# A change to a kernel

A Trainium2 kernel in raw Bass. Each change is traced through the code before it is run; then its result is given, and at the end why.

## The inputs

From the reference program:

~~~python
kernel_name = 'mk_xattn_ffn_d2_seqx_r4_64bb9f'
~~~

The reference program's inputs, by name, type and shape:

~~~text
x: float32 [8, 256, 512]
ctx_2048: float32 [8, 256, 512]
L0_xattn_wq: float32 [512, 2048]
L0_xattn_wk: float32 [512, 512]
L0_xattn_wv: float32 [512, 512]
L0_xattn_wo: float32 [2048, 512]
L0_xattn_wk_ctx: float32 [512, 512]
L0_xattn_wv_ctx: float32 [512, 512]
L0_xattn_q_norm_w: float32 [128]
L0_xattn_k_norm_w: float32 [128]
L0_ffn_w1: float32 [2048, 512]
L0_ffn_w2: float32 [512, 2048]
L1_xattn_W_qkv: float32 [1536, 512]
L1_xattn_W_o: float32 [512, 512]
L1_xattn_beta_q: float32 []
L1_xattn_beta_k: float32 []
L1_xattn_gate: float32 []
L1_xattn_log_tau: float32 []
L1_ffn_w_gate: float32 [2048, 512]
L1_ffn_w_up: float32 [2048, 512]
L1_ffn_w_down: float32 [512, 2048]
L1_ffn_ln_weight: float32 [2048]
~~~

## The kernel

This version passes the check below. Parts that the changes do not touch are left out, as marked.

~~~python
from contextlib import ExitStack
import numpy as np
import concourse.bass as bass
from concourse import mybir
F32 = mybir.dt.float32
F32R = mybir.dt.float32r
BF16 = mybir.dt.bfloat16
F16 = mybir.dt.float16
ALU = mybir.AluOpType
ACT = mybir.ActivationFunctionType
AX = mybir.AxisListType.X
NB = 8
NT = 16
D = 512
DH = 128
FF = 2048
SCALE = float(1.0 / np.sqrt(128))
TOPK = 54
MAGIC = 1536.0
MASK = -float(2.0 ** 126)
class Lane:
    def __init__(self, eng, name, sem):
        self.e = eng
        self.name = name
        self.sem = sem
        self.n = 0
        self.seen = {}
    def wait(self, *tokens):
        for t in tokens:
            if t is not None and self.seen.get(t[0], 0) < t[2]:
                self.seen[t[0]] = t[2]
                self.e.wait_ge(t[1], t[2])
    def sig(self, ins):
        self.n += 1
        ins.then_inc(self.sem, 1)
        return (self.name, self.sem, self.n)
class Slot:
    def __init__(self, name, sem):
        self.name = name
        self.sem = sem
        self.n = 0
    def go(self, lane, out, in_):
        self.n += 16
        lane.e.dma_start(out, in_).then_inc(self.sem, 16)
        return (self.name, self.sem, self.n)
def block_kernel(nc, a, out):
    with ExitStack() as top:
        sem = lambda n: top.enter_context(nc.semaphore(n))
        V = Lane(nc.vector, "v", sem("s_v"))
        A = Lane(nc.scalar, "a", sem("s_a"))
        G = Lane(nc.gpsimd, "g", sem("s_g"))
        P = Lane(nc.tensor, "p", sem("s_p"))
        S = Lane(nc.sync, "s", sem("s_s"))
        slot = lambda n: Slot(n, sem("d_" + n))
        ot_dram = nc.dram_tensor("ot_scratch", (NT, 4, 128, 2, 512), F32, kind="Internal").ap()
        x2_dram = nc.dram_tensor("x2_scratch", (NT, 128, D), F32, kind="Internal").ap()
        def sb(stack, name, shape, dt):
            return stack.enter_context(nc.sbuf_tensor(name, shape, dt))
        banks = [top.enter_context(nc.psum_tensor(f"bank{i}", [128, 512], F32)) for i in range(4)]
        quad = top.enter_context(nc.psum_tensor("quad", [128, 4, 512], F32))
        idf = sb(top, "idf", [128, 128], F32)
        idb = sb(top, "idb", [128, 128], BF16)
        idh = sb(top, "idh", [128, 128], F16)
# ... lines 64 to 72 left out
        def everyone(*tokens):
            for lane in (V, A, G, P, S):
                lane.wait(*tokens)
        everyone(t_id, t_const)
        def split(raw, hi, lo, ready, hi_on):
            if hi_on == "a":
                A.wait(*ready)
                t = A.sig(nc.scalar.copy(hi, raw))
            else:
                V.wait(*ready)
                t = V.sig(nc.vector.tensor_copy(hi, raw))
            V.wait(t, *ready)
            u = V.sig(nc.vector.tensor_tensor(lo, raw, hi.bitcast(F32), ALU.subtract))
            return t, u
        def rstd_of(var_eps, rs):
            return G.sig(nc.gpsimd.tensor_tensor(rs, var_eps, half[:, 0:var_eps.shape[1]], ALU.pow))
        def attention():
# ... lines 90 to 136 left out
            PT = [sb(st, f"PT{j}", [128, 2, 512], F32R) for j in range(2)]
            OT = [sb(st, f"OT{j}", [128, 512], F32R) for j in range(2)]
# ... lines 139 to 186 left out
            def ln_b(b, t):
                j = 4 * b + 2 + t
                x = stg[:, j % 2, :]
                V.wait(ev["ln rs", j])
                ev["ln", j] = V.sig(nc.vector.tensor_scalar(x, x, mv[:, 2 * t:2 * t + 1], rs[:, t:t + 1],
                                                            ALU.subtract, ALU.mult))
# ... lines 193 to 388 left out
            NBLK = 8 * NB
# ... lines 390 to 464 left out
        def here(*more):
            return [(x.name, x.sem, x.n) for x in (P, V, A, G)] + list(more)
# ... lines 467 to 486 left out
        def quantise(x, amax, col, xh, ready):
            V.wait(*ready)
            V.wait(V.sig(nc.vector.tensor_scalar(col[:, 0:1], amax, 1e-5, None, ALU.max)))
            V.wait(V.sig(nc.vector.reciprocal(col[:, 1:2], col[:, 0:1])))
            V.wait(V.sig(nc.vector.tensor_scalar(col[:, 2:3], col[:, 1:2], 127.0, None, ALU.mult)))
            return V.sig(nc.vector.tensor_scalar(xh, x, col[:, 2:3], MAGIC, ALU.mult, ALU.add))
# ... lines 493 to 497 left out
            gam = sb(st, "gam", [128, 2, 8], F32)
# ... lines 499 to 522 left out
            xn = sb(st, "xn", [128, 512], F32)
            xh = sb(st, "xh", [128, 512], F16)
# ... lines 525 to 527 left out
            hh = sb(st, "hh", [128, 2048], F16)
            hT = sb(st, "hT", [128, 2048], BF16)
            cl = sb(st, "cl", [128, 2, 32], F32)
# ... lines 531 to 536 left out
            def loads(n):
                if n >= NT:
                    return
                S.wait(ev.get(("out", n - 3)))
                ev["x", n] = d_x[n % 3].go(S, xr[:, n % 3, :], a["x"][n])
                for g in range(4):
                    c = 4 * n + g
                    S.wait(ev.get(("y mm", c - 6)))
                    ev["ot", c] = d_ot[c % 6].go(S, ot[:, c % 6].bitcast(F32), ot_dram[n, g])
# ... lines 546 to 609 left out
                ev["hh", n] = V.sig(nc.vector.tensor_scalar(hh[:], vq[:], MAGIC, None, ALU.add))
# ... lines 611 to 623 left out
            def down(n):
                c = cl[:, n % 2, :]
                P.wait(ev["hT", n], ev.get(("x2", n - 1)))
                for k in range(16):
                    m = nc.tensor.matmul(bM[:], hT[:, k * 128:k * 128 + 128], w2[:, k * 512:k * 512 + 512],
                                         start=(k == 0), stop=(k == 15))
                ev["down", n] = P.sig(m)
                V.wait(ev["down", n])
                x = xr[:, n % 3, :]
                ev["x2", n] = V.sig(nc.vector.scalar_tensor_tensor(x, bM[:], c[:, 23:24], x, ALU.mult, ALU.add))
                S.wait(ev["x2", n])
                ev["out", n] = d_o[n % 3].go(S, x2_dram[n], x)
# ... lines 636 to 655 left out
        def layer1(start):
# ... lines 657 to 663 left out
            co = sb(st, "co", [128, 16], F32)
# ... lines 665 to 701 left out
            lnw = sb(st, "lnw", [128, 2048], F32)
            xs = sb(st, "xs", [128, 2, 2, 512], F32)
            x3 = sb(st, "x3", [128, 2, 2, 512], F32)
            cn = sb(st, "cn", [128, 2, 2, 512], F32)
            kT = [sb(st, f"akT{j}", [128, 4, 256], F32R) for j in range(2)]
            vv = [sb(st, f"avv{j}", [128, 2, 512], F32R) for j in range(2)]
            xn = sb(st, "axn", [128, 512], F32)
            xT = [sb(st, f"axT{j}", [128, 4, 256], F32R) for j in range(2)]
            qT = [sb(st, f"aqT{j}", [128, 4, 256], F32R) for j in range(2)]
            oT = qT
            pT = [sb(st, f"apT{j}", [128, 2, 256], F32R) for j in range(2)]
            sc = sb(st, "sc", [128, 2, 256], F32)
            wk = sb(st, "wk", [128, 256], F32)
            pm = sb(st, "pm", [128, 2, 256], F32)
            fn = sb(st, "fn", [128, 512], F32)
            xh = sb(st, "bxh", [128, 512], F16)
            xq = sb(st, "bxq", [128, 512], BF16)
            sg = sb(st, "sg", [128, 2, 512], F32)
            h = sb(st, "bh", [128, 2048], F32)
            hw = sb(st, "bhw", [128, 2048], F32)
            hh = sb(st, "bhh", [128, 2048], F16)
            hT = sb(st, "bhT", [128, 2048], BF16)
            cl = sb(st, "bcl", [128, 2, 2, 64], F32)
# ... lines 725 to 731 left out
            d_x = [slot("l_x0"), slot("l_x1"), slot("l_x2"), slot("l_x3")]
            d_o = [slot("l_o0"), slot("l_o1"), slot("l_o2"), slot("l_o3")]
            ev = {}
            fr = {"bT": None, "A0": None, "A1": None, "bM": None}
            def loads(b):
                for t in range(2):
                    n = 2 * b + t
                    S.wait(ev.get(("x3", n - 4)))
                    ev["x", n] = d_x[n % 4].go(S, xs[:, b % 2, t, :], x2_dram[n])
            def ctx(b):
                for c, (src, dst) in enumerate((("ctxT", kT), ("ctx", vv))):
                    for t in range(2):
                        S.wait(ev.get(("cn free", c, t)))
                        tl = d_c[2 * c + t].go(S, cn[:, c, t, :], a[src][2 * b + t])
                        if c == 0:
                            r = cn[:, 0, t, :].rearrange("p (k n) -> p k n", k=4)
                            d0, d1 = (dst[j][:, :, t * 128:t * 128 + 128] for j in range(2))
                            prior = ev.get(("s done", b - 1))
                        else:
                            r = cn[:, 1, t, :]
                            d0, d1 = (dst[j][:, t, :] for j in range(2))
                            prior = ev.get(("o mm", b - 1))
                        _, u = split(r, d0, d1, [tl, prior], "v")
                        ev["cn free", c, t] = ev["ctx", b] = u
            def stats(n, x, ready, c):
                V.wait(*ready)
                V.wait(V.sig(nc.vector.bn_stats(c[:, 0:6], x)))
                V.wait(V.sig(nc.vector.bn_aggr(c[:, 6:8], c[:, 0:6])))
                G.wait(V.sig(nc.vector.tensor_scalar(c[:, 8:9], c[:, 7:8], 1e-5, None, ALU.add)))
                return rstd_of(c[:, 8:9], c[:, 9:10])
            def xa(b):
                for t in range(2):
                    n = 2 * b + t
                    c = cl[:, b % 2, t, :]
                    x = xs[:, b % 2, t, :]
                    V.wait(stats(n, x, [ev["x", n]], c), ev.get("xn free"))
                    tn = V.sig(nc.vector.tensor_scalar(xn[:], x, c[:, 6:7], c[:, 9:10], ALU.subtract, ALU.mult))
                    P.wait(tn, fr["bT"])
                    for k in range(4):
                        m = nc.tensor.transpose(bT[:, k * 128:k * 128 + 128], xn[:, k * 128:k * 128 + 128], idf[:])
                    tp = P.sig(m)
                    ev["xn free"] = tp
                    s = slice(t * 128, t * 128 + 128)
                    _, u = split(bT[:].rearrange("p (k n) -> p k n", k=4), xT[0][:, :, s], xT[1][:, :, s],
                                 [tp, ev.get(("q mm", b - 1))], "a")
                    fr["bT"] = ev["xT", b] = u
            def xb(b):
                P.wait(ev["xT", b])
                for j in range(2):
                    P.wait(fr[f"A{j}"])
                    for mm in range(2):
                        m0 = (2 * j + mm) * 128
                        n = 0
                        for p, q in ((0, 0), (1, 0), (0, 1)):
                            for k in range(4):
                                m = nc.tensor.matmul(bA[j][:, mm * 256:mm * 256 + 256], wq[p][:, k, m0:m0 + 128],
                                                     xT[q][:, k, :], start=(n == 0), stop=(n == 11))
                                n += 1
                    tp = P.sig(m)
                    d = [qT[i][:, 2 * j:2 * j + 2, :] for i in range(2)]
                    _, u = split(bA[j][:].rearrange("p (m n) -> p m n", m=2), d[0], d[1],
                                 [tp, ev.get(("y mm", 2 * b - 1))], "a")
                    fr[f"A{j}"] = ev["qT", b] = u
                ev["q mm", b] = tp
            def xc(b, t):
                n = 2 * b + t
                c = cl[:, b % 2, t, :]
                P.wait(ev["qT", b], ev["ctx", b], fr[f"A{t}"])
                i = 0
                for p, q in ((0, 0), (1, 0), (0, 1)):
                    for k in range(4):
                        m = nc.tensor.matmul(bA[t][:, 0:256], qT[p][:, k, t * 128:t * 128 + 128], kT[q][:, k, :],
                                             start=(i == 0), stop=(i == 11))
                        i += 1
                tp = P.sig(m)
                ev["s mm", n] = tp
                if t:
                    ev["s done", b] = tp
                s = sc[:, t, :]
                V.wait(tp, ev.get(("exp", n - 2)))
                ts = V.sig(nc.vector.tensor_scalar(s, bA[t][:, 0:256], co[:, 11:12], None, ALU.mult))
                fr[f"A{t}"] = ts
                V.wait(ts)
                V.wait(V.sig(nc.vector.max(c[:, 16:24], s)))
                ts = V.sig(nc.vector.tensor_scalar(s, s, c[:, 16:17], None, ALU.subtract))
                A.wait(ts, ev.get(("pm", n - 2)), ev.get(("p turn", b - 1)))
                te = A.sig(nc.scalar.activation(pm[:, t, :], s, ACT.Exp))
                ev["exp", n] = te
                V.wait(ts)
                src = s
                for r in range(7):
                    V.wait(V.sig(nc.vector.max(c[:, 24:32], src)))
                    if r < 6:
                        V.wait(V.sig(nc.vector.match_replace(wk[:], c[:, 24:32], src, -3.0e38)))
                        src = wk[:]
                thr = c[:, 24 + (TOPK - 49):25 + (TOPK - 49)]
                V.wait(te)
                V.wait(V.sig(nc.vector.scalar_tensor_tensor(pm[:, t, :], s, thr, pm[:, t, :], ALU.is_ge, ALU.mult,
                                                            accum_out=c[:, 32:33])))
                V.wait(V.sig(nc.vector.reciprocal(c[:, 33:34], c[:, 32:33])))
                ev["pm", n] = V.sig(nc.vector.tensor_scalar(pm[:, t, :], pm[:, t, :], c[:, 33:34], None, ALU.mult))
            def xd(b):
                P.wait(ev["pm", 2 * b], ev["pm", 2 * b + 1], fr["bT"])
                for k in range(2):
                    for t in range(2):
                        o = k * 256 + t * 128
                        m = nc.tensor.transpose(bT[:, o:o + 128], pm[:, t, k * 128:k * 128 + 128], idf[:])
                tp = P.sig(m)
                ev["p turn", b] = tp
                _, u = split(bT[:].rearrange("p (k n) -> p k n", k=2), pT[0][:], pT[1][:],
                             [tp, ev.get(("o mm", b - 1))], "a")
                fr["bT"] = ev["pT", b] = u
            def xe(b):
                P.wait(ev["pT", b])
                for j in range(2):
                    P.wait(fr[f"A{j}"])
                    for mm in range(2):
                        m0 = (2 * j + mm) * 128
                        n = 0
                        for p, q in ((0, 0), (1, 0), (0, 1)):
                            for k in range(2):
                                m = nc.tensor.matmul(bA[j][:, mm * 256:mm * 256 + 256], vv[p][:, k, m0:m0 + 128],
                                                     pT[q][:, k, :], start=(n == 0), stop=(n == 5))
                                n += 1
                    tp = P.sig(m)
                    d = [oT[i][:, 2 * j:2 * j + 2, :] for i in range(2)]
                    _, u = split(bA[j][:].rearrange("p (m n) -> p m n", m=2), d[0], d[1], [tp, ev["s done", b]], "a")
                    fr[f"A{j}"] = ev["oT", b] = u
                ev["o mm", b] = tp
            def xf(b, t):
                n = 2 * b + t
                P.wait(ev["oT", b], fr[f"A{t}"])
                i = 0
                for p, q in ((0, 0), (1, 0), (0, 1)):
                    for k in range(4):
                        m = nc.tensor.matmul(bA[t][:], oT[p][:, k, t * 128:t * 128 + 128], wo[q][:, k, :],
                                             start=(i == 0), stop=(i == 11))
                        i += 1
                tp = P.sig(m)
                ev["y mm", n] = tp
                V.wait(tp, ev.get(("out", n - 4)))
                fr[f"A{t}"] = ev["x3", n] = V.sig(nc.vector.tensor_tensor(x3[:, b % 2, t, :], bA[t][:],
                                                                          xs[:, b % 2, t, :], ALU.add))
            def fa(n):
                b, t = divmod(n, 2)
                c = cl[:, b % 2, t, :]
                x = x3[:, b % 2, t, :]
                V.wait(stats(n, x, [ev["x3", n]], c))
                V.wait(V.sig(nc.vector.tensor_scalar(fn[:], x, c[:, 6:7], c[:, 9:10], ALU.subtract, ALU.mult)))
                tm = V.sig(nc.vector.tensor_reduce(c[:, 10:11], fn[:], AX, ALU.max, apply_absolute_value=True))
                tq = quantise(fn[:], c[:, 10:11], c[:, 11:14], xh[:], [tm, ev.get(("xt", n - 1))])
                V.sig(nc.vector.tensor_scalar(c[:, 34:35], c[:, 11:12], 1.0 / 127, gam[:, 0, 0:1], ALU.mult, ALU.mult))
                ev["cg", n] = V.sig(nc.vector.tensor_scalar(c[:, 35:36], c[:, 11:12], 1.0 / 127, gam[:, 1, 0:1],
                                                            ALU.mult, ALU.mult))
                P.wait(tq, fr["bT"])
                bank = bT[:].bitcast(F16)
                for k in range(4):
                    m = nc.tensor.transpose(bank[:, k * 128:k * 128 + 128], xh[:, k * 128:k * 128 + 128], idh[:])
                tp = P.sig(m)
                ev["xt", n] = tp
                A.wait(tp, ev.get(("g mm", n - 1)))
                fr["bT"] = ev["xq", n] = A.sig(nc.scalar.activation(xq[:], bank[:, 0:512], ACT.Copy, bias=-MAGIC))
            def fb(n):
                b, t = divmod(n, 2)
                c = cl[:, b % 2, t, :]
                P.wait(ev["xq", n])
                for j in range(4):
                    u = 2 * (j % 2)
                    P.wait(ev.get(("gu", u)))
                    for w, o in ((wg, 0), (wu, 1)):
                        for k in range(4):
                            m = nc.tensor.matmul(quad[:, u + o, :], xq[:, k * 128:k * 128 + 128],
                                                 w[:, k * 2048 + j * 512:k * 2048 + j * 512 + 512],
                                                 start=(k == 0), stop=(k == 3))
                        tp = P.sig(m)
                        if o == 0:
                            A.wait(tp, ev["cg", n], ev.get(("gu", u)))
                            ta = A.sig(nc.scalar.activation(sg[:, j % 2, :], quad[:, u, :], ACT.Silu,
                                                            scale=c[:, 34:35]))
                    V.wait(tp, ta, ev.get(("ssq", n - 1)), ev.get(("hw", n - 1)))
                    ev["gu", u] = V.sig(nc.vector.scalar_tensor_tensor(h[:, j * 512:j * 512 + 512], quad[:, u + 1, :],
                                                                       c[:, 35:36], sg[:, j % 2, :], ALU.mult,
                                                                       ALU.mult))
                ev["g mm", n] = tp
                G.wait(ev["gu", 2], ev["gu", 0], ev.get(("hh", n - 1)), ev.get(("ssq", n - 1)))
                ev["hw", n] = G.sig(nc.gpsimd.tensor_tensor(hw[:], h[:], lnw[:], ALU.mult))
                A.wait(ev["gu", 2], ev["gu", 0], ev.get(("ht", n - 1)))
                ev["ssq", n] = A.sig(nc.scalar.activation(hh[:], h[:], ACT.Square, accum_out=c[:, 36:37]))
                V.wait(ev["ssq", n])
                V.wait(V.sig(nc.vector.tensor_scalar(c[:, 37:38], c[:, 36:37], 1.0 / 2048, 1e-6, ALU.mult, ALU.add)))
                G.wait((V.name, V.sem, V.n))
                ev["rms", n] = rstd_of(c[:, 37:38], c[:, 38:39])
            def fc(n):
                b, t = divmod(n, 2)
                c = cl[:, b % 2, t, :]
                V.wait(ev["rms", n], ev["hw", n])
                V.wait(V.sig(nc.vector.tensor_reduce(c[:, 39:40], hw[:], AX, ALU.max, apply_absolute_value=True)))
                V.wait(V.sig(nc.vector.tensor_scalar(c[:, 40:41], c[:, 39:40], c[:, 38:39], 1e-5, ALU.mult, ALU.max)))
                V.wait(V.sig(nc.vector.reciprocal(c[:, 41:42], c[:, 40:41])))
                V.sig(nc.vector.tensor_scalar(c[:, 43:44], c[:, 40:41], 1.0 / 127, gam[:, 2, 0:1], ALU.mult, ALU.mult))
                V.wait(V.sig(nc.vector.tensor_scalar(c[:, 42:43], c[:, 41:42], 127.0, c[:, 38:39], ALU.mult, ALU.mult)))
                ev["hh", n] = V.sig(nc.vector.tensor_scalar(hh[:], hw[:], c[:, 42:43], MAGIC, ALU.mult, ALU.add))
            def fd(n):
                b, t = divmod(n, 2)
                c = cl[:, b % 2, t, :]
                P.wait(ev["hh", n])
                bank = bT[:].bitcast(F16)
                for j in range(2):
                    P.wait(fr["bT"])
                    for k in range(8):
                        m = nc.tensor.transpose(bank[:, k * 128:k * 128 + 128],
                                                hh[:, (8 * j + k) * 128:(8 * j + k) * 128 + 128], idh[:])
                    tp = P.sig(m)
                    A.wait(tp, ev.get(("down", n - 1)))
                    fr["bT"] = A.sig(nc.scalar.activation(hT[:, j * 1024:j * 1024 + 1024], bank, ACT.Copy, bias=-MAGIC))
                ev["ht", n] = tp
                P.wait(fr["bT"], fr["bM"])
                for k in range(16):
                    m = nc.tensor.matmul(bM[:], hT[:, k * 128:k * 128 + 128], wd[:, k * 512:k * 512 + 512],
                                         start=(k == 0), stop=(k == 15))
                ev["down", n] = P.sig(m)
                V.wait(ev["down", n])
                x = x3[:, b % 2, t, :]
                fr["bM"] = V.sig(nc.vector.scalar_tensor_tensor(x, bM[:], c[:, 43:44], x, ALU.mult, ALU.add))
                S.wait(fr["bM"])
                ev["out", n] = d_o[n % 4].go(S, out[n], x)
            loads(0)
            for b in range(NB + 1):
                x_ = b < NB
                f_ = b >= 1
                n = 2 * (b - 1)
                if x_:
                    if b + 1 < NB:
                        loads(b + 1)
                    ctx(b)
                    xa(b)
                if f_:
                    fa(n)
                if x_:
                    xb(b)
                if f_:
                    fb(n)
                if x_:
                    xc(b, 0)
                    xc(b, 1)
                if f_:
                    fc(n)
                    fa(n + 1)
                    fd(n)
                    fb(n + 1)
                if x_:
                    xd(b)
                    xe(b)
                if f_:
                    fc(n + 1)
                    fd(n + 1)
                if x_:
                    xf(b, 0)
                    xf(b, 1)
            S.wait(*[ev["out", n] for n in range(NT - 4, NT)])
# ... lines 992 to 998 left out
def kernel(**inputs):
# ... lines 1000 to 1004 left out
    ctx = f["ctx_2048"].reshape(NT, 128, D)
    inv = (1.0 / np.float32(10000.0) ** (np.arange(0, 128, 2, dtype=np.float32) / np.float32(128))).astype(np.float32)
    fr = np.outer(np.arange(256, dtype=np.float32), inv).astype(np.float32)
# ... lines 1008 to 1012 left out
    row = lambda w: np.broadcast_to(w[None], (128, 128))
# ... lines 1014 to 1044 left out
    aps = {k[3:]: nc.dram_tensor(k, v.shape, mybir.dt.from_np(v.dtype), kind="ExternalInput").ap()
           for k, v in arrays.items()}
    out = nc.dram_tensor("out_0", (NT, 128, D), F32, kind="ExternalOutput").ap()
# ... lines 1048 to 1051 left out
~~~

## The check

Each version is built for the chip and then run in the instruction-level simulator with its race detector on. The run must end, and the outputs must be finite and agree with the reference within bounds. A version can fail by a data race, a semaphore race, a deadlock, NaN or inf, wrong values, a read of memory that it has not written, or a refusal by the build. The simulator fills memory that was never written with NaN and refuses most reads of bytes that still belong to an earlier tile. The race detector takes semaphore waits and drains, with what follows from them, as order. Queue order serves between TensorE's matmuls and transposes, except in the row-tile case below; on another engine it does not order a compute instruction's write after an earlier compute instruction's read, whatever the distance. It also counts as data races, when nothing orders them, two engines on one PSUM bank and 32-partition quadrant, reads included; two matmuls from different row tiles of one tiling mode into one bank and quadrant; and two Pool instructions in which different Q7 cores both read or both write the same 16 partitions, the cores being counted from each operand's start partition. A wait on an engine's compute instruction covers its earlier compute instructions. Most reads of SBUF or PSUM bytes last written under another tensor's name are refused, padding included.

## Change 1, to the kernel above

~~~diff
--- before.py
+++ after.py
@@ -700,18 +700,17 @@
                                                  ALU.mult, ALU.mult))
             V.wait(t_co)
             lnw = sb(st, "lnw", [128, 2048], F32)
-            xs = sb(st, "xs", [128, 2, 2, 512], F32)
-            x3 = sb(st, "x3", [128, 2, 2, 512], F32)
+            xs = sb(st, "xs", [128, 5, 2, 512], F32)
             cn = sb(st, "cn", [128, 2, 2, 512], F32)
             kT = [sb(st, f"akT{j}", [128, 4, 256], F32R) for j in range(2)]
             vv = [sb(st, f"avv{j}", [128, 2, 512], F32R) for j in range(2)]
-            xn = sb(st, "axn", [128, 512], F32)
+            xn = sb(st, "axn", [128, 2, 512], F32)
             xT = [sb(st, f"axT{j}", [128, 4, 256], F32R) for j in range(2)]
             qT = [sb(st, f"aqT{j}", [128, 4, 256], F32R) for j in range(2)]
-            oT = qT
+            oT = [sb(st, f"aoT{j}", [128, 4, 256], F32R) for j in range(2)]
             pT = [sb(st, f"apT{j}", [128, 2, 256], F32R) for j in range(2)]
             sc = sb(st, "sc", [128, 2, 256], F32)
-            wk = sb(st, "wk", [128, 256], F32)
+            wk = sb(st, "wk", [128, 2, 256], F32)
             pm = sb(st, "pm", [128, 2, 256], F32)
             fn = sb(st, "fn", [128, 512], F32)
             xh = sb(st, "bxh", [128, 512], F16)
@@ -719,9 +718,10 @@
             sg = sb(st, "sg", [128, 2, 512], F32)
             h = sb(st, "bh", [128, 2048], F32)
             hw = sb(st, "bhw", [128, 2048], F32)
+            junk = sb(st, "junk", [128, 512], BF16)
             hh = sb(st, "bhh", [128, 2048], F16)
             hT = sb(st, "bhT", [128, 2048], BF16)
-            cl = sb(st, "bcl", [128, 2, 2, 64], F32)
+            cl = sb(st, "bcl", [128, 5, 2, 64], F32)
             bA = [banks[0], banks[1]]
             bM, bT = banks[2], banks[3]
             d_l = slot("l_ln")
@@ -729,52 +729,94 @@
             V.wait(t_ln)
             G.wait(t_ln)
             d_c = [slot("l_c0"), slot("l_c1"), slot("l_c2"), slot("l_c3")]
-            d_x = [slot("l_x0"), slot("l_x1"), slot("l_x2"), slot("l_x3")]
-            d_o = [slot("l_o0"), slot("l_o1"), slot("l_o2"), slot("l_o3")]
+            d_x = [slot(f"l_x{j}") for j in range(10)]
+            d_o = [slot(f"l_o{j}") for j in range(10)]
             ev = {}
             fr = {"bT": None, "A0": None, "A1": None, "bM": None}
+            queues = {}
+            def start_q(key, gen):
+                queues[key] = gen
+            def pull(key):
+                if next(queues[key], "end") == "end":
+                    del queues[key]
+            def fill(count):
+                for _ in range(count):
+                    if not queues:
+                        return
+                    key = next(iter(queues))
+                    gen = queues.pop(key)
+                    if next(gen, "end") != "end":
+                        queues[key] = gen
+            def finish(key):
+                while key in queues:
+                    pull(key)
+                    other = [k for k in queues if k != key]
+                    if key in queues and other:
+                        k = other[0]
+                        gen = queues.pop(k)
+                        if next(gen, "end") != "end":
+                            queues[k] = gen
+            def col(n):
+                return cl[:, n // 2 % 5, n % 2, :]
+            def row(n):
+                return xs[:, n // 2 % 5, n % 2, :]
             def loads(b):
+                if b >= NB:
+                    return
                 for t in range(2):
                     n = 2 * b + t
-                    S.wait(ev.get(("x3", n - 4)))
-                    ev["x", n] = d_x[n % 4].go(S, xs[:, b % 2, t, :], x2_dram[n])
-            def ctx(b):
-                for c, (src, dst) in enumerate((("ctxT", kT), ("ctx", vv))):
-                    for t in range(2):
-                        S.wait(ev.get(("cn free", c, t)))
-                        tl = d_c[2 * c + t].go(S, cn[:, c, t, :], a[src][2 * b + t])
-                        if c == 0:
-                            r = cn[:, 0, t, :].rearrange("p (k n) -> p k n", k=4)
-                            d0, d1 = (dst[j][:, :, t * 128:t * 128 + 128] for j in range(2))
-                            prior = ev.get(("s done", b - 1))
-                        else:
-                            r = cn[:, 1, t, :]
-                            d0, d1 = (dst[j][:, t, :] for j in range(2))
-                            prior = ev.get(("o mm", b - 1))
-                        _, u = split(r, d0, d1, [tl, prior], "v")
-                        ev["cn free", c, t] = ev["ctx", b] = u
-            def stats(n, x, ready, c):
+                    S.wait(ev.get(("out", n - 10)))
+                    ev["x", n] = d_x[n % 10].go(S, row(n), x2_dram[n])
+            def ctx(b, c):
+                if b < 0 or b >= NB:
+                    return
+                src, dst = (("ctxT", kT), ("ctx", vv))[c]
+                for t in range(2):
+                    S.wait(ev.get(("cn free", c, t)))
+                    tl = d_c[2 * c + t].go(S, cn[:, c, t, :], a[src][2 * b + t])
+                    if c == 0:
+                        r = cn[:, 0, t, :].rearrange("p (k n) -> p k n", k=4)
+                        d0, d1 = (dst[j][:, :, t * 128:t * 128 + 128] for j in range(2))
+                        prior = ev.get(("s mm", 2 * b - 1))
+                    else:
+                        r = cn[:, 1, t, :]
+                        d0, d1 = (dst[j][:, t, :] for j in range(2))
+                        prior = ev.get(("o mm", b - 1))
+                    A.wait(tl, prior)
+                    th = A.sig(nc.scalar.copy(d0, r))
+                    G.wait(tl, th)
+                    u = G.sig(nc.gpsimd.tensor_tensor(d1, r, d0.bitcast(F32), ALU.subtract))
+                    ev["cn free", c, t] = ev["ctx", b, c] = u
+            def stats(x, ready, c):
                 V.wait(*ready)
-                V.wait(V.sig(nc.vector.bn_stats(c[:, 0:6], x)))
-                V.wait(V.sig(nc.vector.bn_aggr(c[:, 6:8], c[:, 0:6])))
+                t = V.sig(nc.vector.bn_stats(c[:, 0:6], x))
+                yield
+                V.wait(t)
+                t = V.sig(nc.vector.bn_aggr(c[:, 6:8], c[:, 0:6]))
+                yield
+                V.wait(t)
                 G.wait(V.sig(nc.vector.tensor_scalar(c[:, 8:9], c[:, 7:8], 1e-5, None, ALU.add)))
-                return rstd_of(c[:, 8:9], c[:, 9:10])
-            def xa(b):
-                for t in range(2):
-                    n = 2 * b + t
-                    c = cl[:, b % 2, t, :]
-                    x = xs[:, b % 2, t, :]
-                    V.wait(stats(n, x, [ev["x", n]], c), ev.get("xn free"))
-                    tn = V.sig(nc.vector.tensor_scalar(xn[:], x, c[:, 6:7], c[:, 9:10], ALU.subtract, ALU.mult))
-                    P.wait(tn, fr["bT"])
-                    for k in range(4):
-                        m = nc.tensor.transpose(bT[:, k * 128:k * 128 + 128], xn[:, k * 128:k * 128 + 128], idf[:])
-                    tp = P.sig(m)
-                    ev["xn free"] = tp
-                    s = slice(t * 128, t * 128 + 128)
-                    _, u = split(bT[:].rearrange("p (k n) -> p k n", k=4), xT[0][:, :, s], xT[1][:, :, s],
-                                 [tp, ev.get(("q mm", b - 1))], "a")
-                    fr["bT"] = ev["xT", b] = u
+                t = rstd_of(c[:, 8:9], c[:, 9:10])
+                yield
+                V.wait(t)
+            def xa(n):
+                c = col(n)
+                x = row(n)
+                yield from stats(x, [ev["x", n]], c)
+                V.wait(ev.get(("xn free", n - 2)))
+                ev["xn", n] = V.sig(nc.vector.tensor_scalar(xn[:, n % 2, :], x, c[:, 6:7], c[:, 9:10],
+                                                            ALU.subtract, ALU.mult))
+                yield
+            def xa_turn(n):
+                P.wait(ev["xn", n], fr["bT"])
+                for k in range(4):
+                    m = nc.tensor.transpose(bT[:, k * 128:k * 128 + 128], xn[:, n % 2, k * 128:k * 128 + 128], idf[:])
+                tp = P.sig(m)
+                ev["xn free", n] = tp
+                s = slice(n % 2 * 128, n % 2 * 128 + 128)
+                _, u = split(bT[:].rearrange("p (k n) -> p k n", k=4), xT[0][:, :, s], xT[1][:, :, s],
+                             [tp, ev.get(("q mm", n // 2 - 1))], "a")
+                fr["bT"] = ev["xT", n // 2] = u
             def xb(b):
                 P.wait(ev["xT", b])
                 for j in range(2):
@@ -790,46 +832,62 @@
                     tp = P.sig(m)
                     d = [qT[i][:, 2 * j:2 * j + 2, :] for i in range(2)]
                     _, u = split(bA[j][:].rearrange("p (m n) -> p m n", m=2), d[0], d[1],
-                                 [tp, ev.get(("y mm", 2 * b - 1))], "a")
+                                 [tp, ev.get(("s mm", 2 * b - 1))], "a")
                     fr[f"A{j}"] = ev["qT", b] = u
+                    fill(2)
                 ev["q mm", b] = tp
-            def xc(b, t):
-                n = 2 * b + t
-                c = cl[:, b % 2, t, :]
-                P.wait(ev["qT", b], ev["ctx", b], fr[f"A{t}"])
+            def xc(n):
+                b, t = divmod(n, 2)
+                P.wait(ev["qT", b], ev["ctx", b, 0], fr[f"A{t}"])
                 i = 0
                 for p, q in ((0, 0), (1, 0), (0, 1)):
                     for k in range(4):
                         m = nc.tensor.matmul(bA[t][:, 0:256], qT[p][:, k, t * 128:t * 128 + 128], kT[q][:, k, :],
                                              start=(i == 0), stop=(i == 11))
                         i += 1
-                tp = P.sig(m)
-                ev["s mm", n] = tp
-                if t:
-                    ev["s done", b] = tp
+                ev["s mm", n] = P.sig(m)
+                A.wait(ev["s mm", n], ev.get(("pm", n - 2)))
+                fr[f"A{t}"] = ev["sc", n] = A.sig(nc.scalar.activation(sc[:, t, :], bA[t][:, 0:256], ACT.Copy,
+                                                                       scale=co[:, 11:12]))
+            def topk(n):
+                t = n % 2
+                c = col(n)
                 s = sc[:, t, :]
-                V.wait(tp, ev.get(("exp", n - 2)))
-                ts = V.sig(nc.vector.tensor_scalar(s, bA[t][:, 0:256], co[:, 11:12], None, ALU.mult))
-                fr[f"A{t}"] = ts
-                V.wait(ts)
-                V.wait(V.sig(nc.vector.max(c[:, 16:24], s)))
-                ts = V.sig(nc.vector.tensor_scalar(s, s, c[:, 16:17], None, ALU.subtract))
-                A.wait(ts, ev.get(("pm", n - 2)), ev.get(("p turn", b - 1)))
-                te = A.sig(nc.scalar.activation(pm[:, t, :], s, ACT.Exp))
-                ev["exp", n] = te
-                V.wait(ts)
-                src = s
-                for r in range(7):
-                    V.wait(V.sig(nc.vector.max(c[:, 24:32], src)))
-                    if r < 6:
-                        V.wait(V.sig(nc.vector.match_replace(wk[:], c[:, 24:32], src, -3.0e38)))
-                        src = wk[:]
-                thr = c[:, 24 + (TOPK - 49):25 + (TOPK - 49)]
-                V.wait(te)
-                V.wait(V.sig(nc.vector.scalar_tensor_tensor(pm[:, t, :], s, thr, pm[:, t, :], ALU.is_ge, ALU.mult,
-                                                            accum_out=c[:, 32:33])))
-                V.wait(V.sig(nc.vector.reciprocal(c[:, 33:34], c[:, 32:33])))
-                ev["pm", n] = V.sig(nc.vector.tensor_scalar(pm[:, t, :], pm[:, t, :], c[:, 33:34], None, ALU.mult))
+                w = wk[:, t, :]
+                V.wait(ev["sc", n])
+                tm = V.sig(nc.vector.max(c[:, 16:24], s))
+                yield
+                V.wait(tm)
+                tn = V.sig(nc.vector.tensor_scalar(c[:, 32:33], c[:, 16:17], -1.0, None, ALU.mult))
+                A.wait(ev["sc", n], tn, ev.get(("p turn", n // 2 - 1)))
+                ev["exp", n] = A.sig(nc.scalar.activation(pm[:, t, :], s, ACT.Exp, bias=c[:, 32:33]))
+                yield
+                top, src = c[:, 16:24], s
+                for r in range(6):
+                    V.wait(tm)
+                    tm = V.sig(nc.vector.match_replace(w, top, src, -3.0e38))
+                    yield
+                    V.wait(tm)
+                    top, src = c[:, 24:32], w
+                    tm = V.sig(nc.vector.max(top, w))
+                    yield
+                V.wait(tm)
+                k = 24 + (TOPK - 49)
+                tm = V.sig(nc.vector.tensor_scalar(c[:, 33:34], c[:, k:k + 1], c[:, 16:17], None, ALU.subtract))
+                yield
+                V.wait(tm)
+                tm = V.sig(nc.vector.tensor_scalar(w, s, c[:, 16:17], c[:, 33:34], ALU.subtract, ALU.is_ge))
+                yield
+                V.wait(tm, ev["exp", n])
+                tm = V.sig(nc.vector.scalar_tensor_tensor(pm[:, t, :], w, 1.0, pm[:, t, :], ALU.mult, ALU.mult,
+                                                          accum_out=c[:, 34:35]))
+                yield
+                V.wait(tm)
+                tm = V.sig(nc.vector.reciprocal(c[:, 35:36], c[:, 34:35]))
+                yield
+                G.wait(tm)
+                ev["pm", n] = G.sig(nc.gpsimd.tensor_scalar(pm[:, t, :], pm[:, t, :], c[:, 35:36], 1.0,
+                                                            ALU.mult, ALU.mult))
             def xd(b):
                 P.wait(ev["pm", 2 * b], ev["pm", 2 * b + 1], fr["bT"])
                 for k in range(2):
@@ -842,7 +900,7 @@
                              [tp, ev.get(("o mm", b - 1))], "a")
                 fr["bT"] = ev["pT", b] = u
             def xe(b):
-                P.wait(ev["pT", b])
+                P.wait(ev["pT", b], ev["ctx", b, 1])
                 for j in range(2):
                     P.wait(fr[f"A{j}"])
                     for mm in range(2):
@@ -855,11 +913,13 @@
                                 n += 1
                     tp = P.sig(m)
                     d = [oT[i][:, 2 * j:2 * j + 2, :] for i in range(2)]
-                    _, u = split(bA[j][:].rearrange("p (m n) -> p m n", m=2), d[0], d[1], [tp, ev["s done", b]], "a")
+                    _, u = split(bA[j][:].rearrange("p (m n) -> p m n", m=2), d[0], d[1],
+                                 [tp, ev.get(("y mm", 2 * b - 1))], "a")
                     fr[f"A{j}"] = ev["oT", b] = u
+                    fill(1)
                 ev["o mm", b] = tp
-            def xf(b, t):
-                n = 2 * b + t
+            def xf(n):
+                b, t = divmod(n, 2)
                 P.wait(ev["oT", b], fr[f"A{t}"])
                 i = 0
                 for p, q in ((0, 0), (1, 0), (0, 1)):
@@ -869,21 +929,32 @@
                         i += 1
                 tp = P.sig(m)
                 ev["y mm", n] = tp
-                V.wait(tp, ev.get(("out", n - 4)))
-                fr[f"A{t}"] = ev["x3", n] = V.sig(nc.vector.tensor_tensor(x3[:, b % 2, t, :], bA[t][:],
-                                                                          xs[:, b % 2, t, :], ALU.add))
+                V.wait(tp)
+                fr[f"A{t}"] = ev["x3", n] = V.sig(nc.vector.tensor_tensor(row(n), bA[t][:], row(n), ALU.add))
             def fa(n):
-                b, t = divmod(n, 2)
-                c = cl[:, b % 2, t, :]
-                x = x3[:, b % 2, t, :]
-                V.wait(stats(n, x, [ev["x3", n]], c))
-                V.wait(V.sig(nc.vector.tensor_scalar(fn[:], x, c[:, 6:7], c[:, 9:10], ALU.subtract, ALU.mult)))
-                tm = V.sig(nc.vector.tensor_reduce(c[:, 10:11], fn[:], AX, ALU.max, apply_absolute_value=True))
-                tq = quantise(fn[:], c[:, 10:11], c[:, 11:14], xh[:], [tm, ev.get(("xt", n - 1))])
-                V.sig(nc.vector.tensor_scalar(c[:, 34:35], c[:, 11:12], 1.0 / 127, gam[:, 0, 0:1], ALU.mult, ALU.mult))
-                ev["cg", n] = V.sig(nc.vector.tensor_scalar(c[:, 35:36], c[:, 11:12], 1.0 / 127, gam[:, 1, 0:1],
+                c = col(n)
+                x = row(n)
+                yield from stats(x, [ev["x3", n]], c)
+                t = V.sig(nc.vector.tensor_scalar(fn[:], x, c[:, 6:7], c[:, 9:10], ALU.subtract, ALU.mult))
+                yield
+                V.wait(t)
+                t = V.sig(nc.vector.tensor_reduce(c[:, 10:11], fn[:], AX, ALU.max, apply_absolute_value=True))
+                yield
+                V.wait(t)
+                t = V.sig(nc.vector.tensor_scalar(c[:, 11:12], c[:, 10:11], 1e-5, None, ALU.max))
+                yield
+                V.wait(t)
+                t = V.sig(nc.vector.reciprocal(c[:, 12:13], c[:, 11:12]))
+                V.sig(nc.vector.tensor_scalar(c[:, 36:37], c[:, 11:12], 1.0 / 127, gam[:, 0, 0:1], ALU.mult, ALU.mult))
+                ev["cg", n] = V.sig(nc.vector.tensor_scalar(c[:, 37:38], c[:, 11:12], 1.0 / 127, gam[:, 1, 0:1],
                                                             ALU.mult, ALU.mult))
-                P.wait(tq, fr["bT"])
+                V.wait(t)
+                t = V.sig(nc.vector.tensor_scalar(c[:, 13:14], c[:, 12:13], 127.0, None, ALU.mult))
+                yield
+                V.wait(t, ev.get(("xt", n - 1)))
+                ev["xh", n] = V.sig(nc.vector.tensor_scalar(xh[:], fn[:], c[:, 13:14], MAGIC, ALU.mult, ALU.add))
+            def fa_turn(n):
+                P.wait(ev["xh", n], fr["bT"])
                 bank = bT[:].bitcast(F16)
                 for k in range(4):
                     m = nc.tensor.transpose(bank[:, k * 128:k * 128 + 128], xh[:, k * 128:k * 128 + 128], idh[:])
@@ -891,12 +962,14 @@
                 ev["xt", n] = tp
                 A.wait(tp, ev.get(("g mm", n - 1)))
                 fr["bT"] = ev["xq", n] = A.sig(nc.scalar.activation(xq[:], bank[:, 0:512], ACT.Copy, bias=-MAGIC))
-            def fb(n):
-                b, t = divmod(n, 2)
-                c = cl[:, b % 2, t, :]
+            def fb(n, hook, count):
+                c = col(n)
                 P.wait(ev["xq", n])
                 for j in range(4):
+                    if j in hook:
+                        hook[j]()
                     u = 2 * (j % 2)
+                    s = slice(j * 512, j * 512 + 512)
                     P.wait(ev.get(("gu", u)))
                     for w, o in ((wg, 0), (wu, 1)):
                         for k in range(4):
@@ -907,88 +980,146 @@
                         if o == 0:
                             A.wait(tp, ev["cg", n], ev.get(("gu", u)))
                             ta = A.sig(nc.scalar.activation(sg[:, j % 2, :], quad[:, u, :], ACT.Silu,
-                                                            scale=c[:, 34:35]))
-                    V.wait(tp, ta, ev.get(("ssq", n - 1)), ev.get(("hw", n - 1)))
-                    ev["gu", u] = V.sig(nc.vector.scalar_tensor_tensor(h[:, j * 512:j * 512 + 512], quad[:, u + 1, :],
-                                                                       c[:, 35:36], sg[:, j % 2, :], ALU.mult,
-                                                                       ALU.mult))
+                                                            scale=c[:, 36:37]))
+                    V.wait(tp, ta, ev.get(("ssq", n - 1, j)), ev.get(("hw", n - 1, j)))
+                    th = ev["gu", u] = V.sig(nc.vector.scalar_tensor_tensor(h[:, s], quad[:, u + 1, :], c[:, 37:38],
+                                                                            sg[:, j % 2, :], ALU.mult, ALU.mult))
+                    G.wait(th, ev.get(("hh", n - 1)))
+                    ev["hw", n, j] = G.sig(nc.gpsimd.tensor_tensor(hw[:, s], h[:, s], lnw[:, s], ALU.mult))
+                    A.wait(th)
+                    ev["ssq", n, j] = A.sig(nc.scalar.activation(junk[:], h[:, s], ACT.Square,
+                                                                 accum_out=c[:, 44 + j:45 + j]))
+                    fill(count)
+                    if j:
+                        hmax(n, j - 1)
                 ev["g mm", n] = tp
-                G.wait(ev["gu", 2], ev["gu", 0], ev.get(("hh", n - 1)), ev.get(("ssq", n - 1)))
-                ev["hw", n] = G.sig(nc.gpsimd.tensor_tensor(hw[:], h[:], lnw[:], ALU.mult))
-                A.wait(ev["gu", 2], ev["gu", 0], ev.get(("ht", n - 1)))
-                ev["ssq", n] = A.sig(nc.scalar.activation(hh[:], h[:], ACT.Square, accum_out=c[:, 36:37]))
-                V.wait(ev["ssq", n])
-                V.wait(V.sig(nc.vector.tensor_scalar(c[:, 37:38], c[:, 36:37], 1.0 / 2048, 1e-6, ALU.mult, ALU.add)))
-                G.wait((V.name, V.sem, V.n))
-                ev["rms", n] = rstd_of(c[:, 37:38], c[:, 38:39])
+            def hmax(n, j):
+                c = col(n)
+                V.wait(ev["hw", n, j])
+                ev["hmax", n] = V.sig(nc.vector.tensor_reduce(c[:, 40 + j:41 + j], hw[:, j * 512:j * 512 + 512], AX,
+                                                              ALU.max, apply_absolute_value=True))
             def fc(n):
-                b, t = divmod(n, 2)
-                c = cl[:, b % 2, t, :]
-                V.wait(ev["rms", n], ev["hw", n])
-                V.wait(V.sig(nc.vector.tensor_reduce(c[:, 39:40], hw[:], AX, ALU.max, apply_absolute_value=True)))
-                V.wait(V.sig(nc.vector.tensor_scalar(c[:, 40:41], c[:, 39:40], c[:, 38:39], 1e-5, ALU.mult, ALU.max)))
-                V.wait(V.sig(nc.vector.reciprocal(c[:, 41:42], c[:, 40:41])))
-                V.sig(nc.vector.tensor_scalar(c[:, 43:44], c[:, 40:41], 1.0 / 127, gam[:, 2, 0:1], ALU.mult, ALU.mult))
-                V.wait(V.sig(nc.vector.tensor_scalar(c[:, 42:43], c[:, 41:42], 127.0, c[:, 38:39], ALU.mult, ALU.mult)))
-                ev["hh", n] = V.sig(nc.vector.tensor_scalar(hh[:], hw[:], c[:, 42:43], MAGIC, ALU.mult, ALU.add))
-            def fd(n):
-                b, t = divmod(n, 2)
-                c = cl[:, b % 2, t, :]
-                P.wait(ev["hh", n])
+                c = col(n)
+                V.wait(ev["ssq", n, 3])
+                t = V.sig(nc.vector.tensor_reduce(c[:, 48:49], c[:, 44:48], AX, ALU.add))
+                yield
+                V.wait(t)
+                t = V.sig(nc.vector.tensor_scalar(c[:, 49:50], c[:, 48:49], 1.0 / 2048, 1e-6, ALU.mult, ALU.add))
+                G.wait(t)
+                tr = rstd_of(c[:, 49:50], c[:, 50:51])
+                yield
+                hmax(n, 3)
+                yield
+                V.wait(ev["hmax", n])
+                t = V.sig(nc.vector.tensor_reduce(c[:, 51:52], c[:, 40:44], AX, ALU.max))
+                yield
+                V.wait(t, tr)
+                t = V.sig(nc.vector.tensor_scalar(c[:, 52:53], c[:, 51:52], c[:, 50:51], 1e-5, ALU.mult, ALU.max))
+                yield
+                V.wait(t)
+                t = V.sig(nc.vector.reciprocal(c[:, 53:54], c[:, 52:53]))
+                V.sig(nc.vector.tensor_scalar(c[:, 55:56], c[:, 52:53], 1.0 / 127, gam[:, 2, 0:1], ALU.mult, ALU.mult))
+                yield
+                V.wait(t)
+                t = V.sig(nc.vector.tensor_scalar(c[:, 54:55], c[:, 53:54], 127.0, c[:, 50:51], ALU.mult, ALU.mult))
+                A.wait(t, ev["hw", n, 3], ev.get(("ht", n - 1, 1)))
+                for j in range(2):
+                    s = slice(j * 1024, j * 1024 + 1024)
+                    ev["hh", n, j] = ev["hh", n] = A.sig(nc.scalar.activation(hh[:, s], hw[:, s], ACT.Copy,
+                                                                              bias=MAGIC, scale=c[:, 54:55]))
+            def turn(n, j):
+                P.wait(ev["hh", n, j], fr["bT"])
                 bank = bT[:].bitcast(F16)
-                for j in range(2):
-                    P.wait(fr["bT"])
-                    for k in range(8):
-                        m = nc.tensor.transpose(bank[:, k * 128:k * 128 + 128],
-                                                hh[:, (8 * j + k) * 128:(8 * j + k) * 128 + 128], idh[:])
-                    tp = P.sig(m)
-                    A.wait(tp, ev.get(("down", n - 1)))
-                    fr["bT"] = A.sig(nc.scalar.activation(hT[:, j * 1024:j * 1024 + 1024], bank, ACT.Copy, bias=-MAGIC))
-                ev["ht", n] = tp
-                P.wait(fr["bT"], fr["bM"])
+                for k in range(8):
+                    m = nc.tensor.transpose(bank[:, k * 128:k * 128 + 128],
+                                            hh[:, (8 * j + k) * 128:(8 * j + k) * 128 + 128], idh[:])
+                tp = ev["ht", n, j] = P.sig(m)
+                A.wait(tp, ev.get(("down", n - 1)))
+                fr["bT"] = ev["hT", n, j] = A.sig(nc.scalar.activation(hT[:, j * 1024:j * 1024 + 1024], bank,
+                                                                       ACT.Copy, bias=-MAGIC))
+            def down(n):
+                c = col(n)
+                P.wait(ev["hT", n, 0], ev["hT", n, 1], fr["bM"])
                 for k in range(16):
                     m = nc.tensor.matmul(bM[:], hT[:, k * 128:k * 128 + 128], wd[:, k * 512:k * 512 + 512],
                                          start=(k == 0), stop=(k == 15))
                 ev["down", n] = P.sig(m)
                 V.wait(ev["down", n])
-                x = x3[:, b % 2, t, :]
-                fr["bM"] = V.sig(nc.vector.scalar_tensor_tensor(x, bM[:], c[:, 43:44], x, ALU.mult, ALU.add))
+                x = row(n)
+                fr["bM"] = V.sig(nc.vector.scalar_tensor_tensor(x, bM[:], c[:, 55:56], x, ALU.mult, ALU.add))
                 S.wait(fr["bM"])
-                ev["out", n] = d_o[n % 4].go(S, out[n], x)
+                ev["out", n] = d_o[n % 10].go(S, out[n], x)
             loads(0)
-            for b in range(NB + 1):
-                x_ = b < NB
-                f_ = b >= 1
-                n = 2 * (b - 1)
+            loads(1)
+            ctx(0, 0)
+            for t in range(2):
+                start_q(("xa", t), xa(t))
+            for t in range(2):
+                finish(("xa", t))
+                xa_turn(t)
+            for s in range(NB + 3):
+                loads(s + 2)
+                x_, o_, f_ = s < NB, 1 <= s <= NB, 2 <= s <= NB + 1
+                o = s - 1
+                n = 2 * (s - 2)
+                m1 = n - 1
+                g_ = 0 <= m1 < NT
+                if f_:
+                    fb(n, {2: lambda: turn(m1, 0), 3: lambda: turn(m1, 1)} if g_ else {}, 3)
+                elif g_:
+                    turn(m1, 0)
+                    turn(m1, 1)
+                if g_:
+                    down(m1)
+                if f_:
+                    start_q(("fa", n + 1), fa(n + 1))
+                    start_q(("fc", n), fc(n))
+                if o_:
+                    finish(("tk", 2 * o))
+                    finish(("tk", 2 * o + 1))
+                    xd(o)
                 if x_:
-                    if b + 1 < NB:
-                        loads(b + 1)
-                    ctx(b)
-                    xa(b)
+                    xb(s)
                 if f_:
-                    fa(n)
+                    finish(("fc", n))
+                    finish(("fa", n + 1))
+                    fa_turn(n + 1)
+                if o_:
+                    xe(o)
+                ctx(s, 1)
+                if s + 1 < NB:
+                    for t in range(2):
+                        start_q(("xa", 2 * s + 2 + t), xa(2 * s + 2 + t))
                 if x_:
-                    xb(b)
+                    xc(2 * s)
+                    fill(2)
+                    xc(2 * s + 1)
+                    start_q(("tk", 2 * s), topk(2 * s))
+                    start_q(("tk", 2 * s + 1), topk(2 * s + 1))
+                if o_:
+                    xf(2 * o)
+                if s + 1 < NB:
+                    finish(("xa", 2 * s + 2))
+                    xa_turn(2 * s + 2)
+                if o_:
+                    xf(2 * o + 1)
+                if s + 1 < NB:
+                    finish(("xa", 2 * s + 3))
+                    xa_turn(2 * s + 3)
+                if o_:
+                    start_q(("fa", 2 * o), fa(2 * o))
                 if f_:
-                    fb(n)
-                if x_:
-                    xc(b, 0)
-                    xc(b, 1)
+                    fb(n + 1, {2: lambda: turn(n, 0), 3: lambda: turn(n, 1)}, 3)
+                    down(n)
+                    start_q(("fc", n + 1), fc(n + 1))
+                ctx(s + 1, 0)
+                if o_:
+                    finish(("fa", 2 * o))
+                    fa_turn(2 * o)
                 if f_:
-                    fc(n)
-                    fa(n + 1)
-                    fd(n)
-                    fb(n + 1)
-                if x_:
-                    xd(b)
-                    xe(b)
-                if f_:
-                    fc(n + 1)
-                    fd(n + 1)
-                if x_:
-                    xf(b, 0)
-                    xf(b, 1)
-            S.wait(*[ev["out", n] for n in range(NT - 4, NT)])
+                    finish(("fc", n + 1))
+            assert not queues
+            S.wait(*[ev["out", n] for n in range(NT)])
             st.close()
         t = attention()
         ones = sb(top, "ones", [128, 128], F32)
~~~

### Trace

1. Diff in order.
 - Buffers: `xs` becomes [128,5,2,512] and absorbs `x3`. `xn` and `wk` double, `oT` gets its own tiles, `junk` is new, and `cl` gets 5 slots.
 - Slots: `d_x` and `d_o` become 10 each.
 - Queues: `queues`, `start_q`, `pull`, `fill`, `finish`, `col`, `row`.
 - `loads` waits on `("out", n - 10)`. `ctx` is split by `c`, with its copy on ACT and its subtract on Pool.
 - `stats`, `xa`, `topk`, `fa` and `fc` are generators. `xa_turn`, `fa_turn`, `turn` and `down` carry the PE parts.
 - `xb`, `xe` have new waits and `fill`. `xc` evacuates on ACT.
 - `fb` works in 512-column pieces with `junk`, `hw`, `hmax`.
 - The driver runs `s` from 0 to 10 as a three-stage pipeline.

2. Space, in bytes per partition.
 - Weights inferred from use: `wg`, `wu`, `wd` 49152 and `wq`, `wo` 32768, giving 81920.
 - `lnw` 8192, `xs` 20480, `cn` 8192, `kT` 8192, `vv` 8192, `xn` 4096: 139264.
 - `xT`, `qT`, `oT` 24576, `pT` 4096, `sc`, `wk`, `pm`, `fn` 8192: 176128.
 - `xh`, `xq` 2048, `sg` 4096, `h`, `hw` 16384, `junk` 1024, `hh`, `hT` 8192, `cl` 2560: 210432.
 - Identities 1024, `co` and `gam` 160, `ones` 512: 212128.
 - The Trainium skill's SBUF page gives about 208 KiB usable, 212992. That leaves less than 900 bytes for hidden constants such as `half`. The printed lines fit; a small doubt remains.

3. New operands. Pool reads `r`, a view of `cn`, and `d0`, both in SBUF, and writes `d1` in SBUF. Its `tensor_scalar` on `pm` is also SBUF to SBUF. No Pool operand is in PSUM. ACT reads `bA` and `bT`, which it may.

4. Does `junk` race, since successive ACT squares write it? `ssq(n,j)` follows `A.wait(th)`. That `th` came after `V.wait(tp, ta, ...)`, and `ta(j)` is an ACT instruction later than `ssq(n,j-1)`. A wait on an ACT instruction covers its earlier ones, so the chain ACT to DVE to ACT orders both writes.

5. `h`, `hw`, `hh`.
 - `h[:, s]` is rewritten after `("ssq", n-1, j)` and `("hw", n-1, j)`.
 - `hw[:, s]` is rewritten after `th` and `("hh", n-1)`. `fc(n-1)` is finished before each `fb(n)`, so that key exists. The DVE `hmax` reads precede `th`.
 - `hh` is rewritten after `("ht", n-1, 1)`. For n = 1, `turn(0,1)` ran inside `fb(1)`, before `fc(1)`.

6. `topk`: the first `max` gives ranks 1 to 8, and six replace-and-max pairs reach ranks 49 to 56. Column 24+5 holds rank 54, matching TOPK. Scores are kept in `sc` and both sides of the comparison subtract the same maximum. `A.wait(..., ("pm", n-2))` protects `sc` and `pm` reuse; `("p turn", n//2 - 1)` is set by the previous `xd`. Values hold.

7. `qT` reuse: `xb(s)` splits after `("s mm", 2b-1)`, set by `xc` in the previous trip. `oT` reuse waits on `("y mm", 2b-1)`, set by `xf` one trip earlier. `kT` for block s+1 is written by `ctx(s+1, 0)` after `xc(2s+1)`, with prior `("s mm", 2s+1)`. Each key exists when it is looked up.

8. `xs` rotation: is the key in `S.wait(ev.get(("out", n - 10)))` recorded when it is looked up? `row(n)` is `xs[:, n // 2 % 5, n % 2, :]`, so tiles n and n-10 share bytes. `ev["out", k]` is set only in `down(k)`. Calls: `loads(0)` and `loads(1)` before the loop, then `loads(s + 2)` as the first line of trip s.
 - s=0, 1, 2: loads 2, 3, 4, tiles 4 to 9. These are first uses of slots 2, 3, 4, so no wait is needed.
 - s=3: `loads(5)`, tiles 10 and 11, slot 0. Tile 10 needs out 0. At s=2, n=0 and `down(n)` follows `fb(n + 1, ...)`, so out 0 exists. Tile 11 needs out 1.

9. Where is `down(1)`? At s=2, m1 = -1, so `g_` is false. At s=3, n=2 and m1=1, so `down(m1)` is called after `fb(2, ...)`, and both come after `loads(5)` in the same trip. `ev.get(("out", 1))` therefore returns None, and `Lane.wait` skips it through `if t is not None`. The load of `x2_dram[11]` goes to `xs[:, 0, 1, :]` with only the wait for out 0 behind it.

10. Who still uses `xs[:, 0, 1, :]`? `down(1)` does `scalar_tensor_tensor(x, bM[:], c[:, 55:56], x, ALU.mult, ALU.add)` with `x = row(1)`, reading and writing those bytes, and then the store of `out[1]` reads them. Could another wait order it? DVE waits on `ev["x", 11]` only inside `xa(11)`, started at s=4. S waits for out 0, which follows `down(0)`'s DVE instruction, not `down(1)`'s. The load's completion semaphore is waited by nobody before `down(1)`. The store is issued from the same S queue, but the Trainium skill's DMA page says two DMAs on one queue are not ordered without a completion wait. So the load and the residual update are unordered.

11. Other trips: s=4 loads tile 13 over tile 3, whose `down(3)` runs later in trip 4. s=5 loads tile 15 over tile 5, likewise. s=6 gives b=8 and returns. Three odd tiles are affected. Even tiles pass: at s=4, out 2 was set at s=3.

12. `cl` uses the same modulus: does it suffer too? `xa(11)` starts in trip 4, after `down(1)` in trip 3 has read `c[:, 55:56]`, and its early columns 0 to 9 differ from 55. No collision.

13. Progress: `finish` pulls its own key each round, and each generator has a finite number of yields. The waits skipped as None block nothing. `down(1)` depends on no later load, so no cycle shows.

14. Weighing. The unguarded load of tile 11 against `down(1)` exists on every schedule and should be reported as a data race. The same overlap probably corrupts the residual of tiles 1, 3 and 5, but the unordered access is the failure met first. A build refusal for space is a lesser possibility, with less than 0.9 KB left for unseen constants.

Verdict before the run: it fails with a data race (chance of passing: 3 in 100).

### Result

The version failed with a data race.

~~~text
RaceCondition: Single-core race (core 0)
READ(xs) without proper synchronization with prior op WRITE(xs) that updates d_l_x1 to 32, but this READ only waited on d_l_x1 >= 16. The prior op is SDMA packets on HWDGE queue of SP (qSPDynamicHW) engines 0,1,2,3,4,5,6,7,8,9,10,11,12,13,14,15 (#311 on engine 0).
Prior Instruction I-17993 :  SP DMACopy out=[dt.float32@xs_set+512:[[5120, 128], [1, 512]]] in=[dt.float32@x2_scratch_set+720896:[[512, 128], [1, 512]]] queue=qSPDynamicHW mode=Copy oob_is_err=True cce_op=AluOpType.bypass single_packet=False ant_dge_precooked=True  update:S[d_l_x1]+=16
Current Instruction I-18136 : DVE TensorScalarPtr wait:S[s_p]>=1188 out=[dt.float32@xs_set+512:[[5120, 128], [1, 512]]] in=[dt.float32@bank2_set:[[512, 128], [1, 512]], dt.float32@bcl_set+119:[[640, 128], [1, 1]], dt.float32@xs_set+512:[[5120, 128], [1, 512]]] op0=AluOpType.mult reverse0=False op1=AluOpType.add reverse1=False apply_transpose=False is_tensor_scalar_addr=False is_scalar_tensor_tensor=True is_tensor_tensor_scan=False negate_second_output=False  update:S[s_v]++1
~~~

## Trying a fix

Steps 8 to 10 found it. The message's `xs_set+512` is tile 11 in `xs[:, 0, 1, :]`: its load raises `d_l_x1` to 32, while `down(1)` on DVE has only waited for 16, tile 1's load. A repair must record `("out", 1)` before `loads(5)` looks it up.

~~~diff
--- before.py
+++ after.py
@@ -1059,5 +1059,4 @@
                 xa_turn(t)
             for s in range(NB + 3):
-                loads(s + 2)
                 x_, o_, f_ = s < NB, 1 <= s <= NB, 2 <= s <= NB + 1
                 o = s - 1
@@ -1072,4 +1071,5 @@
                 if g_:
                     down(m1)
+                loads(s + 2)
                 if f_:
                     start_q(("fa", n + 1), fa(n + 1))
~~~

In trips 3, 4 and 5 `down(m1)` now records out 1, 3 and 5 before the loads of tiles 11, 13 and 15, so S waits for each store and the residual update behind it. The even keys date from the trip before. Tiles loaded in trip s are first read by `xa` in trip s + 1, and every wait still names an earlier token, so no deadlock follows. Space is unchanged. A second fault behind the first remains the main risk. Chance of passing: 88 in 100.

The patched version passed the check.

The run confirms that with `loads(s + 2)` after `down(m1)` no fault is left that the check reports; the patched version was not run on a chip. The patch cures the fault, since each reload now waits for the store of the tile it replaces. It gives up part of the prefetch: in trips 3 to 5 the even tile's load, whose key already existed, is also issued after `down(m1)`. Moving only the odd tile's load there would keep that part; this was not run. The sentence of the try that a repair must record `("out", 1)` earlier is too strict: a residual buffer apart from `xs`, as before the change, would also avoid the overlap.

## Why change 1 failed

A lookup that tolerates a missing key orders nothing unless the key is recorded before the lookup is made. This follows from `ev.get` and from `if t is not None` in `Lane.wait`. Before the change, `x3` held the residual apart from `xs`, and the `xs` reload waited on `("x3", n - 4)`, already recorded when looked up.

On a chip the failing version can be harmed too: the load can replace tile 1's residual before it is added.

The trace in hindsight. Steps 8 to 10 decided it and hold.

The overlaps that step 11 lists for tiles 13 and 15 follow from the same order of calls, but the failing run stopped before reaching them. The moved call covers them as well.

The space doubt of steps 2 and 14, which rested on unseen constants, is settled, since the build produced a program that ran. The patched version keeps the rotation, `junk` and the top-k code, so the passing run agrees with steps 4 to 7 and 12.

To carry over. When a buffer rotation is guarded by a dictionary lookup that tolerates a missing key, check for each reused slot, odd and even tiles separately, that the key is recorded before it is looked up, or that another wait orders the load after the slot's last use.
